# A change to a kernel

A Trainium2 kernel in raw Bass. Each change is traced through the code before it is run; then its result is given, and at the end why.

## The inputs

From the reference program:

~~~python
kernel_name = 'mk_seq_postln_d2_jaxref_r8_7576e4'
~~~

The reference program's inputs, by name, type and shape:

~~~text
L0_attn_x: float32 [2, 1024, 128]
L0_attn_W_K: float32 [16, 64, 128]
L0_attn_W_Q: float32 [16, 64, 128]
L0_attn_W_V: float32 [16, 64, 128]
L0_attn_W_O: float32 [128, 1024]
L0_ffn_W_r: float32 [128, 128]
L0_ffn_W_k: float32 [128, 128]
L0_ffn_W_v: float32 [128, 128]
L0_ffn_mu_r: float32 [128]
L0_ffn_mu_k: float32 [128]
L1_attn_bv_q: float32 [16, 8]
L1_attn_bv_k: float32 [16, 8]
L1_attn_bv_v: float32 [16, 8]
L1_ffn_Wr: float32 [128, 8]
L1_ffn_br: float32 [8]
L1_ffn_W1: float32 [8, 128, 128]
L1_ffn_b1: float32 [8, 128]
L1_ffn_W2: float32 [8, 128, 128]
L1_ffn_b2: float32 [8, 128]
~~~

## The kernel

This version passes the check below. Parts that the changes do not touch are left out, as marked.

~~~python
from contextlib import ExitStack
import concourse.bass as bass
from concourse import mybir
ALU = mybir.AluOpType
ACT = mybir.ActivationFunctionType
AX = mybir.AxisListType
F32 = mybir.dt.float32
F32R = mybir.dt.float32r
BF16 = mybir.dt.bfloat16
P = 128
B = 2
T = 1024
NB = T // P
HALF = 512
# ... lines 15 to 17 left out
SLOTS = 3
# ... lines 19 to 26 left out
    return what not in ("k", "q", "v") or s <= (STEPS - 3 if what == "v" else STEPS - 2)
def slots_of():
    at, users, free = {}, {}, 0
    before = {}
    fills = [(-1, "q"), (-1, "k"), (-2, "v"), (-1, "v")]
    fills += [(s, what) for s in range(STEPS) for what in TILES if has(s, what)]
    for fill in fills:
        wide = 2 if isinstance(fill[1], tuple) and fill[1][0] >= 4 else 1
        at[fill] = [(free + n) % SLOTS for n in range(wide)]
        before[fill] = [(users[slot], n) for n, slot in enumerate(at[fill]) if slot in users]
        for n, slot in enumerate(at[fill]):
# ... lines 38 to 43 left out
def turn(n, what):
    return n * 2 + 1 + "qk".index(what)
def place(s, i):
    return s * NB + PLACE[i]
def softmax_attention(nc, psum, x_t, w_kq, w_v, tril, z_t, wo, w_o, w_o_loaded):
    with ExitStack() as ctx:
        def sb(name, shape, dt=F32):
            return ctx.enter_context(nc.sbuf_tensor("a0_" + name, shape, dt))
        def sem(name):
            return ctx.enter_context(nc.semaphore("a0_" + name))
        tiles = [psum[:, 2 * n * HALF:2 * (n + 1) * HALF] for n in range(SLOTS)]
# ... lines 55 to 68 left out
        row_sum = sb("sum", [P, 2, NB])
# ... lines 70 to 83 left out
        high_ready = sem("high_ready")
        low_ready = sem("low_ready")
        v_ready = sem("v_ready")
        scores_ready = sem("scores_ready")
# ... lines 88 to 96 left out
        def tile_of(s, what, n=0):
            return tiles[SLOT_AT[s, what][n]]
        def scored(s, what, i, h):
# ... lines 100 to 102 left out
            col = h * HALF + sum((j + 1) * P for j in what[:what.index(i)])
# ... lines 104 to 106 left out
        def _(sp):
# ... lines 108 to 117 left out
        def _(pe):
# ... lines 119 to 137 left out
            def scores(s, what):
                par = s % 2
                for i in what:
                    keys = slice(i * P, (i + 1) * P)
                    out = [scored(s, what, i, h) for h in range(2)]
                    pieces = PIECES[i] if i >= 4 else [(0, 0, (i + 1) * P)]
                    for n, (col, q0, width) in enumerate(pieces):
                        cut = slice(col - pieces[0][0], col - pieces[0][0] + width)
                        for k_part, q_part in ((k_hi, q_hi), (k_hi, q_lo), (k_lo, q_hi)):
                            for h in range(2):
                                rows = slice(h * DH0, (h + 1) * DH0)
                                m = pe.matmul(out[h][:, cut], k_part[par][rows, keys], q_part[par][rows, q0:q0 + width],
                                              start=(k_part is k_hi and q_part is q_hi), stop=(k_part is k_lo))
                                if k_part is k_lo and n == len(pieces) - 1:
                                    m.then_inc(scores_ready, 1)
            def weigh(s, i):
                pe.wait_ge(v_scaled_ready, place(s, i) + 1)
                if PLACE[i] == 0 and s > 0:
                    pe.wait_ge(z_copied, s)
                w = (i + 1) * P
                for c0, c1 in ((0, min(w, HALF)), (HALF, w)):
                    if c1 <= c0:
                        continue
                    for h in range(2):
                        m = pe.matmul(z_acc[h * DH0:(h + 1) * DH0, c0:c1], v_scaled[i][:, h, :],
                                      e[h][i][:, c0:c1], start=(PLACE[i] == 0),
                                      stop=True, skip_group_check=True)
                m.then_inc(z_steps, 1)
# ... lines 166 to 173 left out
            def fill(s, what):
# ... lines 175 to 208 left out
        def _(act):
# ... lines 210 to 216 left out
            def values(v):
                act.wait_ge(v_psum, v + 1)
                first = v - v % 2
# ... lines 220 to 261 left out
        def _(dve):
            def low(n, what):
# ... lines 264 to 268 left out
                else:
                    nc.vector.scalar_tensor_tensor(q_lo[n % 2][:, :], tile[:, :], -DH0 ** -0.5, q_hi[n % 2][:, :].bitcast(F32),
                                                   ALU.mult, ALU.subtract).then_inc(low_ready, 1)
            def minimum(s, what, i):
                w = (i + 1) * P
                weighed_before(dve, s, i)
                for h in range(2):
                    dve.wait_ge(scores_ready, number(s, what[-1], h) + 1)
# ... lines 277 to 283 left out
            def split_x(b):
                dve.wait_ge(x_high_ready, b + 1)
                nc.vector.tensor_tensor(x_lo[:, b * T:(b + 1) * T], x_raw[b], x_hi[:, b * T:(b + 1) * T].bitcast(F32),
                                        ALU.subtract).then_inc(x_low_ready, 1)
            nc.vector.memset(masks[:, 0:T - P], 0.0).then_inc(masks_ready, 1)
            dve.wait_ge(w_high_ready, 1)
            nc.vector.tensor_tensor(w_lo[:, 0:2 * P], w_raw[:, 0:2 * P], w_hi[:, 0:2 * P].bitcast(F32),
                                    ALU.subtract).then_inc(w_low_ready, 1)
            split_x(0)
            dve.wait_ge(w_high_ready, 2)
            nc.vector.tensor_tensor(wv_lo[:, :], wv_raw, wv_hi[:, :].bitcast(F32), ALU.subtract).then_inc(w_low_ready, 1)
            dve.wait_ge(tril_loaded, 16)
            nc.vector.tensor_scalar(masks[:, T - P:T], tril_raw, -1e30, 1e30, ALU.mult, ALU.add).then_inc(masks_ready, 1)
# ... lines 297 to 300 left out
            nc.vector.tensor_tensor(w_lo[:, 2 * P:], w_raw[:, 2 * P:], w_hi[:, 2 * P:].bitcast(F32),
                                    ALU.subtract).then_inc(w_low_ready, 1)
# ... lines 303 to 328 left out
        def _(pool):
            def scale_values(s, i):
# ... lines 331 to 335 left out
                nc.gpsimd.tensor_tensor(v_scaled[i][:, :, :], v_all[:, at:at + P].rearrange("p (h d) -> p h d", h=2),
                                        row_rec[:, i, :].unsqueeze(2).broadcast_to([P, 2, DH0]), ALU.mult).then_inc(v_scaled_ready, 1)
# ... lines 338 to 340 left out
GB = HALF // P
GROUPS = B * NB // GB
# ... lines 343 to 360 left out
def norm_apply(nc, dve, norm, g, y, out, ready):
# ... lines 362 to 365 left out
    for j in range(GB):
        last = nc.vector.tensor_scalar(out[:, j, :], y[:, j, :], moments[:, j, 0:1], std[:, j:j + 1],
                                       ALU.subtract, ALU.mult)
    last.then_inc(ready, 1)
H1 = 16
# ... lines 371 to 396 stand in the diff
        def sem(name):
# ... lines 398 to 404 stand in the diff
        x2 = sb("x2", [P, B * NB, P])
        work = sb("work", [P, 8 * T])
        FREE = iter(range(0, QUADS * T, HALF))
        def in_work(width=HALF):
# ... lines 409 to 412 left out
        gate = [in_work() for _ in range(2)]
        y1 = [blocks(in_work()) for _ in range(2)]
        y2 = [blocks(in_work()) for _ in range(2)]
        k_act = in_work()
# ... lines 417 to 433 stand in the diff
        setup_done = sem("setup_done")
        out_ready = sem("out_ready")
# ... lines 436 to 445 left out
        y1_ready = sem("y1_ready")
        gated_ready = sem("gated_ready")
# ... lines 448 to 469 stand in the diff
        steps_done = sem("steps_done")
        masked_ready = sem("masked_ready")
        rows_ready = sem("rows_ready")
        y3_ready = sem("y3_ready")
        norm1 = norm_buffers(sb, sem, "norm1")
        norm2 = norm_buffers(sb, sem, "norm2")
# ... lines 476 to 551 stand in the diff
            def project(g, half):
                for j in range(half * GB // 2, (half + 1) * GB // 2):
                    n = g * GB + j
                    for pair in range(PAIRS):
# ... lines 556 to 585 left out
            pe.wait_ge(w_o_loaded, 16)
# ... lines 587 to 589 left out
            project(1, 1)
            transpose1(0)
# ... lines 592 to 598 stand in the diff
            project(3, 0)
            transpose2(0)
# ... lines 601 to 606 left out
            value(2)
            receptance_and_key(3)
# ... lines 609 to 661 stand in the diff
            def transposed1(g):
                act.wait_ge(x1t_psum, g + 1)
                b, t0 = g // 2, g % 2 * HALF
                nc.scalar.activation(x1t[:, b, 1 + t0:1 + t0 + HALF], bank_b[g], ACT.Copy).then_inc(x1t_ready, 1)
# ... lines 666 to 668 left out
                for n, c in ((0, OMR), (1, OMK)):
                    nc.scalar.activation(mixed[n][g % 2], x1t[:, b, t0:t0 + HALF], ACT.Identity,
                                         scale=cols[:, c:c + 1]).then_inc(prev_ready, 1)
            def relu_and_gates(g):
# ... lines 673 to 675 left out
                nc.scalar.activation(k_act, bank_a[g], ACT.Relu).then_inc(relu_ready, 1)
                act.wait_ge(rk_psum, 2 * g + 2)
# ... lines 678 to 688 stand in the diff
            norm_root(nc, act, norm1, 1, eps[:, :])
            relu_and_gates(0)
            transposed1(1)
# ... lines 692 to 722 stand in the diff
        @block.vector
        def _(dve):
            def sign(out, x, tmp, n):
# ... lines 726 to 728 left out
                nc.vector.tensor_tensor(out, out, tmp, ALU.subtract).then_inc(signs_ready, 1)
# ... lines 730 to 739 left out
            def mix(g):
                b, t0 = g // 2, g % 2 * HALF
                for n, c in ((0, MU_R), (1, MU_K)):
                    dve.wait_ge(prev_ready, 2 * g + n + 1)
                    nc.vector.scalar_tensor_tensor(mixed[n][g % 2], x1t[:, b, 1 + t0:1 + t0 + HALF], cols[:, c:c + 1],
                                                   mixed[n][g % 2], ALU.mult, ALU.add).then_inc(mixed_in, 1)
            def activate_key(g):
                dve.wait_ge(relu_ready, g + 1)
                nc.vector.tensor_tensor(k_act, bank_a[g], k_act, ALU.mult).then_inc(k_act_ready, 1)
            def residual2(g):
# ... lines 750 to 753 left out
                nc.vector.tensor_tensor(y2[g % 2], blocks(bank_a[g]), blocks(gate[g % 2]), ALU.mult).then_inc(gated_ready, 1)
                dve.wait_ge(gated_ready, g + 1)
                nc.vector.tensor_tensor(y2[g % 2], y2[g % 2], x1[:, rows(g), :], ALU.add).then_inc(y2_ready, 1)
                dve.wait_ge(y2_ready, g + 1)
# ... lines 758 to 780 stand in the diff
            nc.vector.tensor_tensor(cols[:, SS:SS + 1], cols[:, SQ:SQ + 1], cols[:, SK:SK + 1], ALU.mult).then_inc(setup_done, 1)
            dve.wait_ge(x_loaded, 16)
            residual1(0)
            apply1(0)
# ... lines 785 to 790 stand in the diff
            residual1(2)
# ... lines 792 to 833 stand in the diff
            def move(s, n):
                j, c = n // QUAD, n % QUAD
# ... lines 836 to 842 stand in the diff
                                      ).then_inc(rows_ready, 1)
            def residual3(s):
                dve.wait_ge(rows_ready, s * MOVES + MOVES)
                b, h0 = s // (QUADS // B), s % (QUADS // B) * (QUAD * DH1)
                x2_part, y3_part = (x[:, bass.ds(b * NB, NB), bass.ds(h0, QUAD * DH1)].rearrange("p n (j d) -> p n j d", j=QUAD)
                                    for x in (x2, y3))
                nc.vector.tensor_tensor(y3_part, out_rows, x2_part, ALU.add).then_inc(y3_ready, 1)
            def statistics3(g):
                dve.wait_ge(y3_ready, (g // (GROUPS // B) + 1) * (QUADS // B))
# ... lines 852 to 894 stand in the diff
PAD = 96
def expert_buffers(nc, ctx, z_t, consts, w_router, b_router, w1, b1, w2, b2):
    def sb(name, shape, dt=F32):
        return ctx.enter_context(nc.sbuf_tensor("e_" + name, shape, dt))
    x = {"consts": sb("consts", [P, 3 * P + E1]), "consts_dram": consts,
         "w_router": sb("wr", [P, 32]), "b_router": sb("br", [P, E1]),
         "w1": z_t[:, 14 * T:15 * T], "w2": z_t[:, 15 * T:16 * T].rearrange("p (e d) -> p e d", e=E1), "b1": sb("b1", [P, E1]),
         "b2": sb("b2", [PAD, GB * P]),
         "w1_hi": sb("w1_hi", [P, E1 * P], F32R), "w1_lo": sb("w1_lo", [P, E1 * P], F32R)}
# ... lines 904 to 907 left out
def mixture_of_experts(nc, ctx, psum, experts, z_t, y3, acc_read, x3_ready, norm3, out):
    N = B * NB
    def sb(name, shape, dt=F32):
        return ctx.enter_context(nc.sbuf_tensor("e_" + name, shape, dt))
    def sem(name):
        return ctx.enter_context(nc.semaphore("e_" + name))
# ... lines 914 to 927 left out
    consts_f = experts["consts"]
    ident = consts_f[:, P:2 * P]
    wr, br, b1s, b2s, w2s = (experts[name] for name in ("w_router", "b_router", "b1", "b2", "w2"))
    w1_hi, w1_lo = experts["w1_hi"], experts["w1_lo"]
# ... lines 932 to 938 stand in the diff
    gxt_hi, gxt_lo = two("gxt_hi", [P, HALF], F32R), two("gxt_lo", [P, HALF], F32R)
    x3 = y3
    x3t = [in_z_t() for _ in range(2)]
# ... lines 942 to 963 left out
    routed = [sem(f"routed{g}") for g in range(GROUPS)]
# ... lines 965 to 984 left out
    stored = [sem(f"stored{g}") for g in range(GROUPS)]
    norm4 = norm_buffers(sb, sem, "norm4")
    def sync_program(sp):
        for g in range(GROUPS):
            sp.wait_ge(final_ready, g + 1)
            sp.dma_start(out[:, rows(g), :], final[:, rows(g), :]).then_inc(stored[g], 16)
        for g in range(GROUPS):
            sp.wait_ge(stored[g], 16)
# ... lines 993 to 998 left out
    def tensor_program(pe):
        def turn_x3(g):
            pe.wait_ge(x3_ready, g + 1)
# ... lines 1002 to 1017 left out
        def places(g):
# ... lines 1019 to 1021 left out
            for back in range(1, GB):
                m = pe.matmul(at[:, back:GB, :], ones[:, :], chosen[g][:, 0:GB - back, :], start=False, stop=True,
                              skip_group_check=True)
            if g >= 1:
                pe.wait_ge(earlier_ready, g)
                m = pe.matmul(at, ones[:, :], earlier[g % 2][:, :].unsqueeze(1).broadcast_to([P, GB, E1]), start=False, stop=True,
                              skip_group_check=True)
# ... lines 1029 to 1075 left out
        for step in range(GROUPS * E1):
# ... lines 1077 to 1129 left out
        for step in range(GROUPS * E1):
# ... lines 1131 to 1150 left out
    def vector_program(dve):
        def wide(x):
            return x[:, :].unsqueeze(2).broadcast_to([P, GB, E1])
        def statistics3(g):
            if g >= 2:
                dve.wait_ge(x3_ready, g - 1)
            norm_statistics(nc, dve, norm3, g, y3[:, rows(g), :])
        def apply3(g):
            norm_apply(nc, dve, norm3, g, y3[:, rows(g), :], x3[:, rows(g), :], x3_ready)
        def choose(g):
# ... lines 1161 to 1176 left out
        def scale(g):
# ... lines 1178 to 1185 left out
            nc.vector.tensor_tensor(gx[p][:, :, :], x3[:, rows(g), :], gate[p][:, :].unsqueeze(2).broadcast_to([P, GB, P]),
                                    ALU.mult).then_inc(gx_ready, 1)
# ... lines 1188 to 1199 left out
        def weigh(g):
            p = g % 2
            dve.wait_ge(places_psum, g + 1)
            nc.vector.tensor_scalar(placed[p][:, :, :], places_bank[g % 2], float(CAPACITY), None,
                                    ALU.is_lt).then_inc(routed[g], 1)
            dve.wait_ge(routed[g], 8)
            nc.vector.tensor_tensor(placed[p][:, :, :], placed[p][:, :, :], chosen[g][:, :, :], ALU.mult).then_inc(routed[g], 1)
            dve.wait_ge(routed[g], 9)
            nc.vector.tensor_tensor(weight[g][:, 0:GB * E1].rearrange("p (j e) -> p j e", j=GB), placed[p][:, :, :],
                                    wide(gate[p]), ALU.mult).then_inc(weight_ready, 1)
        def low_part(g):
            dve.wait_ge(gxt_high, g + 1)
            nc.vector.tensor_tensor(gxt_lo[g % 2][:, :], turned_bank[g % 2], gxt_hi[g % 2][:, :].bitcast(F32),
                                    ALU.subtract).then_inc(gxt_ready, 1)
# ... lines 1214 to 1249 left out
        for step in range(GROUPS * E1):
# ... lines 1251 to 1271 left out
        statistics4(GROUPS - 1)
        apply4(GROUPS - 1)
# ... lines 1274 to 1296 stand in the diff
    from concourse.bass_utils import run_bass_kernel_spmd
    x = {name: np.asarray(value) for name, value in inputs.items()}
    def rows(y):
# ... lines 1300 to 1305 stand in the diff
        "w_kq": heads[0:2].reshape(2, PAIRS, P, P).transpose(1, 3, 0, 2).reshape(PAIRS * P, 2 * P),
        "w_v": heads[2].reshape(PAIRS // 2, 2 * P, P).transpose(0, 2, 1).reshape(PAIRS // 2 * P, 2 * P),
        "w_o": x["L0_attn_W_O"].reshape(P, PAIRS, P).transpose(2, 1, 0),
# ... lines 1309 to 1314 stand in the diff
        "w1": x["L1_ffn_W1"].transpose(1, 0, 2),
        "b1": x["L1_ffn_b1"].T,
        "w2": x["L1_ffn_W2"].transpose(1, 0, 2),
        "b2": x["L1_ffn_b2"],
        "consts": np.concatenate([np.tril(np.ones((P, P))), np.eye(P), np.triu(np.ones((P, P))),
                                  np.tile(np.arange(e1, 0, -1), (P, 1))], axis=1).astype(np.float32),
# ... lines 1321 to 1329 left out
~~~

## The check

Each version is built for the chip and then run in the instruction-level simulator with its race detector on. The run must end, and the outputs must be finite and agree with the reference within bounds. A version can fail by a data race, a semaphore race, a deadlock, NaN or inf, wrong values, a read of memory that it has not written, or a refusal by the build. The simulator fills memory that was never written with NaN and refuses most reads of bytes that still belong to an earlier tile. The race detector takes semaphore waits and drains, with what follows from them, as order. Queue order serves between TensorE's matmuls and transposes, except in the row-tile case below; on another engine it does not order a compute instruction's write after an earlier compute instruction's read, whatever the distance. It also counts as data races, when nothing orders them, two engines on one PSUM bank and 32-partition quadrant, reads included; two matmuls from different row tiles of one tiling mode into one bank and quadrant; and two Pool instructions in which different Q7 cores both read or both write the same 16 partitions, the cores being counted from each operand's start partition. A wait on an engine's compute instruction covers its earlier compute instructions. Most reads of SBUF or PSUM bytes last written under another tensor's name are refused, padding included.

## Change 1, to the kernel above

~~~diff
--- before.py
+++ after.py
@@ -371,26 +371,33 @@
 DH1 = 8
 QUAD = 4
 QUADS = B * H1 // QUAD
-PARTS = 3
-STACK = 96
-BLOCK_STEPS = [[0], [1], [2], [3], [4, 5], [6, 7]]
-KEY_PIECES = {0: [(0, 0, 512), (512, 512, 512)], 1: [(128, 128, 384), (512, 512, 512)],
-              2: [(256, 256, 256), (512, 512, 512)], 3: [(384, 384, 128), (512, 512, 512)],
-              4: [(512, 512, 512)], 5: [(128, 640, 384)], 6: [(0, 768, 256)], 7: [(256, 896, 128)]}
-SPAN = [(0, 1024), (128, 1024), (256, 1024), (384, 1024), (128, 1024), (0, 384)]
-RING1 = 3
-NS = len(BLOCK_STEPS)
-NT = NS * QUAD
-WEIGH_BEHIND = (5, 6)
-TURN_AT = (22, 5)
+PARTS = 4
+ROWS = PARTS * DH1
+CUTS = [[(0, 0, 512)], [(0, 512, 512)], [(3, 384, 128), (1, 128, 384)], [(1, 512, 512)], [(2, 256, 256), (6, 768, 256)],
+        [(2, 512, 512)], [(3, 512, 512)], [(4, 512, 512)], [(7, 896, 128), (5, 640, 384)]]
+NT = len(CUTS)
+DIAGONALS = {0: 128, 2: 128, 4: 256, 7: 128, 8: 128}
+LOW_HALF_DONE = 4
+RING1 = 6
+BEHIND = 2
 MOVES = QUAD * QUAD
-PREPARE_AT = 12
-STATISTICS_AT = (10, 13)
-SPLIT_AT = (5, 8)
-def pieces_at(at):
-    return [(back, k, p) for back in (1, 0) for k in range(NS) for p in range(2)
-            if (k + 1) * QUAD - 1 + WEIGH_BEHIND[p] - back * NT == at]
-def mix_and_sigmoid_attention(nc, psum, x_rows, wo, w_o_loaded, w_rkv, columns, sign_v, z_t, q_parts, k_parts, y3, acc_read, x3_ready, norm3, experts, last_part):
+FILLS = [[(0, 0), (0, 1)], [(1, 0), (1, 1)], [(2, 0), (2, 1)], "q", [(3, 0)], [(3, 1)], "k", [(4, 0)], [(4, 1)],
+         [(5, 0), (5, 1)], [(6, 0), (6, 1)], [(7, 0), (7, 1)], [(8, 0), (8, 1)]]
+def sigmoid_slots():
+    at, before, users, free = {}, {}, {}, 0
+    fills = [(-1, "q"), (-1, "k")]
+    fills += [(s, unit) for s in range(QUADS) for what in FILLS for unit in ([what] if what in ("q", "k") else what)
+              if unit not in ("q", "k") or s < QUADS - 1]
+    for fill in fills:
+        slot = free % SLOTS
+        at[fill] = slot
+        if slot in users:
+            before[fill] = users[slot]
+        users[slot] = fill
+        free += 1
+    return at, before
+SIGMOID_SLOT_AT, SIGMOID_USED_BEFORE = sigmoid_slots()
+def mix_and_sigmoid_attention(nc, psum, x_rows, wo, w_o_loaded, w_rkv, columns, sign_v, choices, z_t, y3, acc_read, x3_ready, norm3, experts, last_part):
     with ExitStack() as ctx:
         def sb(name, shape, dt=F32):
             return ctx.enter_context(nc.sbuf_tensor("m_" + name, shape, dt))
@@ -398,7 +405,7 @@
             return ctx.enter_context(nc.semaphore("m_" + name))
         bank_a = [psum[:, g * HALF:(g + 1) * HALF] for g in range(GROUPS)]
         bank_b = [psum[:, (GROUPS + g) * HALF:(GROUPS + g + 1) * HALF] for g in range(GROUPS)]
-        tiles = [psum[:, 2 * n * HALF:2 * (n + 1) * HALF] for n in range(SLOTS)]
+        slots = [psum[:, 2 * n * HALF:2 * (n + 1) * HALF] for n in range(SLOTS)]
         acc = psum[:, 2 * SLOTS * HALF:]
         def blocks(x):
             return x.rearrange("p (j d) -> p j d", j=GB)
@@ -417,17 +424,18 @@
         rest = in_work()
         squares = work[:, 0:T]
         out_rows = work[:, T:T + NB * QUAD * DH1].rearrange("p (n j d) -> p n j d", n=NB, j=QUAD)
-        a = [[z_t[:, (j * RING1 + n) * T:(j * RING1 + n + 1) * T] for n in range(RING1)] for j in range(QUAD)]
+        a = [z_t[:, n * 2 * T:(n + 1) * 2 * T].rearrange("p (j q) -> p j q", j=QUAD) for n in range(RING1)]
         w3 = sb("w3", [P, 3, P])
         cols = sb("cols", [P, 8])
         sv = sb("sv", [P, P])
         sign_tmp = k_act[:, 0:P]
         x1t = sb("x1t", [P, B, T + 1])
         eps = sb("eps", [P, 1])
-        parts = [sb(f"part{n}", [P, B * T], BF16) for n in range(PARTS)]
-        signed = [sb(f"signed{n}", [P, B * T], BF16) for n in range(PARTS)]
-        q_stack = [sb(f"q{n}", [STACK, QUAD, T], BF16) for n in range(2)]
-        k_stack = [sb(f"k{n}", [STACK, QUAD, T], BF16) for n in range(2)]
+        xt_hi, xt_lo = sb("xt_hi", [P, B * T], F32R), sb("xt_lo", [P, B * T], F32R)
+        q_stack = [sb(f"q{n}", [P, T], F32R) for n in range(2)]
+        k_stack = [sb(f"k{n}", [P, T], F32R) for n in range(2)]
+        choice = sb("choice", [P, QUAD, 2, 2, P])
+        choose = sb("choose", [P, QUAD, 2, 2, P], F32R)
         values = [sb(f"v{n}", [P, NB, QUAD, 32]) for n in range(2)]
         x_loaded = sem("x_loaded")
         small_loaded = sem("small_loaded")
@@ -448,22 +456,17 @@
         y2_ready = sem("y2_ready")
         x2_ready = sem("x2_ready")
         x2t_psum = sem("x2t_psum")
-        high_ready = sem("high_ready")
-        rest_ready = sem("rest_ready")
-        mid_ready = sem("mid_ready")
-        parts_ready = sem("parts_ready")
-        signed_ready = sem("signed_ready")
-        parts_stored = [sem(f"parts_stored{b}") for b in range(B)]
+        x2t_high = sem("x2t_high")
+        split_ready = sem("split_ready")
         signs_half = sem("signs_half")
         signs_ready = sem("signs_ready")
-        zeroed = sem("zeroed")
         b2_zeroed = sem("b2_zeroed")
         experts_loaded = sem("experts_loaded")
         w1_high = sem("w1_high")
         values_zeroed = sem("values_zeroed")
-        first_queries = sem("first_queries")
-        first_keys = sem("first_keys")
-        stacked = [sem(f"stacked{n}") for n in range(2)]
+        choose_ready = sem("choose_ready")
+        stack_psum = sem("stack_psum")
+        stack_ready = sem("stack_ready")
         values_ready = sem("values_ready")
         scores_ready = sem("scores_ready")
         attn_ready = sem("attn_ready")
@@ -476,76 +479,35 @@
         ident, from_key_on = experts["consts"][:, P:2 * P], experts["consts"][:, 2 * P:3 * P]
         EXPERT_LOADS = len(experts["loads"])
         MU_R, MU_K, SQ, SK, OMR, OMK, SS = range(7)
-        LOADS = 2 * PARTS * PARTS * 16
         block = ctx.enter_context(nc.Block())
-        def first(s):
-            return isinstance(s, int) and s == 0
         def rows(g):
             return slice(g * GB, (g + 1) * GB)
         def tokens(g):
             return slice(g * HALF, (g + 1) * HALF)
-        def stack_loads(s):
-            h0, b = s % (QUADS // B) * (QUAD * DH1), s // (QUADS // B)
-            for n in range(PARTS):
-                for c in range(PARTS):
-                    yield (slice((n * PARTS + c) * DH1, (n * PARTS + c + 1) * DH1),
-                           q_parts[n, bass.ds(h0, QUAD * DH1), bass.ds(b * T, T)].rearrange("(j d) t -> d j t", j=QUAD),
-                           k_parts[c, bass.ds(h0, QUAD * DH1), bass.ds(b * T, T)].rearrange("(j d) t -> d j t", j=QUAD))
+        def tile_number(s, t):
+            return s * NT + t
+        def masks_done(s, t):
+            return s * len(DIAGONALS) + sum(at <= t for at in DIAGONALS)
         @block.sync
         def _(sp):
             sp.dma_start(x1[:, :, :], x_rows).then_inc(x_loaded, 16)
             sp.dma_start(cols[:, 0:4], columns).then_inc(small_loaded, 16)
+            sp.dma_start(choice[:, :, :, :, :], choices).then_inc(small_loaded, 16)
             sp.dma_start(sv[:, :], sign_v.partition_broadcast(P)).then_inc(small_loaded, 16)
             sp.dma_start(experts["consts"][:, :], experts["consts_dram"]).then_inc(small_loaded, 16)
             sp.dma_start(w3[:, :, :], w_rkv).then_inc(small_loaded, 16)
-            def store(g):
-                stored = parts_stored[g // (GROUPS // B)]
-                sp.wait_ge(parts_ready, g + 1)
-                for n in range(PARTS):
-                    sp.dma_start(q_parts[n, :, tokens(g)], parts[n][:, tokens(g)]).then_inc(stored, 16)
-                sp.wait_ge(signed_ready, (g + 1) * PARTS)
-                for n in range(PARTS):
-                    sp.dma_start(k_parts[n, :, tokens(g)], signed[n][:, tokens(g)]).then_inc(stored, 16)
-            def load(s, par):
-                for r, q_src, k_src in stack_loads(s):
-                    sp.dma_start(q_stack[par][r, :, :], q_src).then_inc(stacked[par], 16)
-                    sp.dma_start(k_stack[par][r, :, :], k_src).then_inc(stacked[par], 16)
-            STORES = GROUPS // B * 2 * PARTS * 16
-            store(0)
-            store(1)
-            sp.wait_ge(zeroed, 4)
-            sp.wait_ge(parts_stored[0], STORES)
-            for r, q_src, _ in stack_loads(0):
-                sp.dma_start(q_stack[0][r, :, :], q_src).then_inc(first_queries, 16)
-            store(2)
-            store(3)
-            load(1, 1)
             sp.wait_ge(b2_zeroed, 2)
             sp.wait_ge(out_ready, GROUPS)
             for dst, src in experts["loads"]:
                 sp.dma_start(dst, src).then_inc(experts_loaded, 16)
-            sp.wait_ge(parts_stored[1], STORES)
-            def body(s, par):
-                sp.wait_ge(scores_ready, (s - 1) * NT)
-                load(s, par)
-            with sp.Fori(1, QUADS // 2) as u:
-                body(u * 2, 0)
-                body(u * 2 + 1, 1)
             last_part["sync"](sp)
         @block.gpsimd
         def _(pool):
             nc.gpsimd.memset(experts["b2"][:, :], 0.0).then_inc(b2_zeroed, 1)
             nc.gpsimd.memset(experts["w_router"][:, :], 0.0).then_inc(b2_zeroed, 1)
-            pool.wait_ge(b2_zeroed, 2)
-            for n in range(2):
-                nc.gpsimd.memset(q_stack[n][64:STACK, :, :], 0.0).then_inc(zeroed, 1)
-                nc.gpsimd.memset(k_stack[n][64:STACK, :, :], 0.0).then_inc(zeroed, 1)
-            pool.wait_ge(zeroed, 4)
             for n in range(2):
                 nc.gpsimd.memset(values[n][:, :, :, :], 0.0).then_inc(values_zeroed, 1)
-            pool.wait_ge(parts_stored[0], GROUPS // B * 2 * PARTS * 16)
-            for r, _, k_src in stack_loads(0):
-                pool.dma_start(k_stack[0][r, :, :], k_src).then_inc(first_keys, 16)
+            pool.wait_ge(small_loaded, 16 * 5)
             last_part["gpsimd"](pool)
         @block.tensor
         def _(pe):
@@ -592,7 +554,7 @@
             project(2, 0)
             receptance_and_key(0)
             value(0)
-            pe.wait_ge(small_loaded, 16 * 4)
+            pe.wait_ge(small_loaded, 16 * 5)
             transpose1(1)
             project(2, 1)
             receptance_and_key(1)
@@ -609,53 +571,73 @@
             value(3)
             transpose2(2)
             transpose2(3)
-            def scores(s, par, at):
-                k, j = at // QUAD, at % QUAD
-                tile = tiles[at % SLOTS]
-                if not (first(s) and at < SLOTS):
-                    pe.wait_ge(attn_ready, s * NT + (at - SLOTS + 1))
-                for i in BLOCK_STEPS[k]:
-                    keys = k_stack[par][:, j, i * P:(i + 1) * P]
-                    for col, q0, width in KEY_PIECES[i]:
-                        m = pe.matmul(tile[:, col:col + width], keys, q_stack[par][:, j, q0:q0 + width], start=True, stop=True)
-                m.then_inc(scores_ready, 1)
-            def weigh(s, par, k, piece):
-                if k == 0 and piece == 0:
+            def slot_free(s, unit):
+                if (s, unit) not in SIGMOID_USED_BEFORE:
+                    return
+                t, user = SIGMOID_USED_BEFORE[s, unit]
+                if user in ("q", "k"):
+                    pe.wait_ge(stack_ready, (t + 1) * 2 + 1 + "qk".index(user))
+                else:
+                    pe.wait_ge(attn_ready, tile_number(t, user[0]) * 2 + user[1] + 1)
+            def stack(s, what):
+                slot_free(s - 1, what)
+                out = slots[SIGMOID_SLOT_AT[s - 1, what]]
+                b, hq, c = s // (QUADS // B), s % (QUADS // B), "qk".index(what)
+                for c0 in (0, HALF):
+                    at = slice(b * T + c0, b * T + c0 + HALF)
+                    pe.matmul(out[:, c0:c0 + HALF], choose[:, hq, c, 0, :], xt_hi[:, at], start=True, stop=False)
+                    m = pe.matmul(out[:, c0:c0 + HALF], choose[:, hq, c, 1, :], xt_lo[:, at], start=False, stop=True)
+                m.then_inc(stack_psum, 1)
+            def scores(s, units):
+                for unit in units:
+                    slot_free(s, unit)
+                t = units[0][0]
+                heads = [2 * pair + h for _, pair in units for h in range(2)]
+                col = 0
+                for i, q0, width in CUTS[t]:
+                    for j in heads:
+                        r = slice(j * ROWS, (j + 1) * ROWS)
+                        c0 = j % 2 * HALF + col
+                        m = pe.matmul(slots[SIGMOID_SLOT_AT[s, (t, j // 2)]][:, c0:c0 + width], k_stack[s % 2][r, i * P:(i + 1) * P],
+                                      q_stack[s % 2][r, q0:q0 + width], start=True, stop=True)
+                        if j % 2 and (i, q0, width) == CUTS[t][-1]:
+                            m.then_inc(scores_ready, 1)
+                    col += width
+            def weigh(s, t):
+                if t == 0:
                     pe.wait_ge(values_ready, s + 1)
-                if k == 0 and first(s):
-                    pe.wait_ge(parts_ready, GROUPS)
-                elif k == 0:
-                    pe.wait_ge(acc_read[piece], s)
-                if piece == 0:
-                    pe.wait_ge(masked_ready, s * NT + (k + 1) * QUAD)
-                i, (col, q0, width) = [(i, cut) for i in BLOCK_STEPS[k] for cut in KEY_PIECES[i]][piece]
-                for j in range(QUAD):
-                    m = pe.matmul(acc[32 * j:32 * j + 32, q0:q0 + width], values[par][:, i, j, :],
-                                  a[j][k % RING1][:, col:col + width], start=(i == 0), stop=True,
-                                  skip_group_check=True)
-                if piece == 1:
-                    m.then_inc(steps_done, 1)
-            def body(s, par):
-                if first(s):
-                    pe.wait_ge(first_queries, LOADS // 2)
-                    pe.wait_ge(first_keys, LOADS // 2)
-                else:
-                    pe.wait_ge(stacked[par], s * (LOADS // 2) + (LOADS // 2 if par else 0))
-                for at in range(NT):
-                    scores(s, par, at)
-                    for back, k, piece in pieces_at(at):
-                        if not (back and first(s)):
-                            weigh(s - back, (par + back) % 2, k, piece)
-            pe.wait_ge(zeroed, 4)
-            body(0, 0)
-            with pe.Fori(0, QUADS // 2 - 1) as u:
-                body(u * 2 + 1, 1)
-                body(u * 2 + 2, 0)
-            body(QUADS - 1, 1)
-            for at in range(NT):
-                for back, k, piece in pieces_at(at):
-                    if back:
-                        weigh(QUADS - 1, 1, k, piece)
+                    pe.wait_ge(acc_read[0], s)
+                if t == 1:
+                    pe.wait_ge(acc_read[1], s)
+                n = tile_number(s, t)
+                pe.wait_ge(attn_ready, 2 * n + 2)
+                if t in DIAGONALS:
+                    pe.wait_ge(masked_ready, masks_done(s, t))
+                col = 0
+                for i, q0, width in CUTS[t]:
+                    for j in range(QUAD):
+                        m = pe.matmul(acc[32 * j:32 * j + 32, q0:q0 + width], values[s % 2][:, i, j, :],
+                                      a[n % RING1][:, j, col:col + width], start=(i == 0), stop=True, skip_group_check=True)
+                    col += width
+                m.then_inc(steps_done, 1)
+            pe.wait_ge(choose_ready, 2)
+            pe.wait_ge(split_ready, GROUPS)
+            stack(0, "q")
+            stack(0, "k")
+            for s in range(QUADS):
+                pe.wait_ge(stack_ready, 2 * s + 2)
+                for what in FILLS:
+                    if what in ("q", "k"):
+                        if s < QUADS - 1:
+                            stack(s + 1, what)
+                        continue
+                    scores(s, what)
+                    t, pair = what[-1]
+                    if pair == 1 and tile_number(s, t) >= BEHIND:
+                        n = tile_number(s, t) - BEHIND
+                        weigh(n // NT, n % NT)
+            for t in range(NT - BEHIND, NT):
+                weigh(QUADS - 1, t)
             last_part["tensor"](pe)
         @block.scalar
         def _(act):
@@ -678,11 +660,9 @@
                 if g >= 2:
                     act.wait_ge(gated_ready, g - 1)
                 nc.scalar.activation(gate[g % 2], bank_b[g], ACT.Sigmoid).then_inc(gate_ready, 1)
-            def high_parts(g):
+            def split_high(g):
                 act.wait_ge(x2t_psum, g + 1)
-                nc.scalar.activation(parts[0][:, tokens(g)], bank_b[g], ACT.Copy).then_inc(high_ready, 1)
-                act.wait_ge(rest_ready, g + 1)
-                nc.scalar.activation(parts[1][:, tokens(g)], rest, ACT.Copy).then_inc(mid_ready, 1)
+                nc.scalar.activation(xt_hi[:, tokens(g)], bank_b[g], ACT.Copy).then_inc(x2t_high, 1)
             act.wait_ge(setup_done, 1)
             norm_root(nc, act, norm1, 0, eps[:, :])
             transposed1(0)
@@ -692,31 +672,29 @@
             norm_root(nc, act, norm2, 0, eps[:, :])
             norm_root(nc, act, norm1, 2, eps[:, :])
             relu_and_gates(1)
-            high_parts(0)
+            split_high(0)
             transposed1(2)
             norm_root(nc, act, norm2, 1, eps[:, :])
             norm_root(nc, act, norm1, 3, eps[:, :])
             relu_and_gates(2)
-            high_parts(1)
+            split_high(1)
             transposed1(3)
             norm_root(nc, act, norm2, 2, eps[:, :])
             relu_and_gates(3)
             norm_root(nc, act, norm2, 3, eps[:, :])
-            high_parts(2)
-            high_parts(3)
-            def body(s):
-                for k in range(NS):
-                    for j in range(QUAD):
-                        at = k * QUAD + j
-                        act.wait_ge(scores_ready, s * NT + (at + 1))
-                        if not (first(s) and k < RING1) and j == 0:
-                            act.wait_ge(steps_done, s * NS + (k - RING1 + 1))
-                        c0, c1 = SPAN[k]
-                        nc.scalar.activation(a[j][k % RING1][:, c0:c1], tiles[at % SLOTS][:, c0:c1], ACT.Sigmoid,
-                                             scale=4.0 * DH1 ** -0.5).then_inc(attn_ready, 1)
-            body(0)
-            with act.Fori(1, QUADS) as s:
-                body(s)
+            split_high(2)
+            split_high(3)
+            def attention(s, t, pair):
+                n = tile_number(s, t)
+                act.wait_ge(scores_ready, 2 * n + pair + 1)
+                if pair == 0 and n >= RING1:
+                    act.wait_ge(steps_done, n - RING1 + 1)
+                nc.scalar.activation(a[n % RING1][:, 2 * pair:2 * pair + 2, :], slots[SIGMOID_SLOT_AT[s, (t, pair)]], ACT.Sigmoid,
+                                     scale=4.0 * DH1 ** -0.5).then_inc(attn_ready, 1)
+            for s in range(QUADS):
+                for t in range(NT):
+                    for pair in range(2):
+                        attention(s, t, pair)
             norm_root(nc, act, norm3, 0, eps[:, :])
             norm_root(nc, act, norm3, 1, eps[:, :])
             last_part["scalar"](act)
@@ -758,23 +736,14 @@
                 norm_statistics(nc, dve, norm2, g, y2[g % 2])
             def apply2(g):
                 norm_apply(nc, dve, norm2, g, y2[g % 2], x2[:, rows(g), :], x2_ready)
-            def low_parts(g):
-                dve.wait_ge(high_ready, g + 1)
-                if g >= 1:
-                    dve.wait_ge(parts_ready, g)
-                nc.vector.tensor_tensor(rest, bank_b[g], parts[0][:, tokens(g)], ALU.subtract).then_inc(rest_ready, 1)
-                dve.wait_ge(mid_ready, g + 1)
-                nc.vector.tensor_tensor(parts[2][:, tokens(g)], rest, parts[1][:, tokens(g)],
-                                        ALU.subtract).then_inc(parts_ready, 1)
-            def signed_parts(g):
-                dve.wait_ge(parts_ready, g + 1)
-                for n in range(PARTS):
-                    nc.vector.tensor_scalar(signed[n][:, tokens(g)], parts[n][:, tokens(g)], cols[:, SS:SS + 1], None,
-                                            ALU.mult).then_inc(signed_ready, 1)
+            def split_low(g):
+                dve.wait_ge(x2t_high, g + 1)
+                nc.vector.tensor_tensor(xt_lo[:, tokens(g)], bank_b[g], xt_hi[:, tokens(g)].bitcast(F32),
+                                        ALU.subtract).then_inc(split_ready, 1)
             nc.vector.memset(eps[:, :], EPS)
             for b in range(B):
                 nc.vector.memset(x1t[:, b, 0:1], 0.0)
-            dve.wait_ge(small_loaded, 16 * 4)
+            dve.wait_ge(small_loaded, 16 * 5)
             nc.vector.tensor_scalar(cols[:, OMR:OMK + 1], cols[:, MU_R:MU_K + 1], -1.0, 1.0, ALU.mult, ALU.add)
             sign(sv[:, :], sv[:, :], sign_tmp, 0)
             sign(cols[:, SQ:SK + 1], cols[:, SQ:SK + 1], sign_tmp[:, 0:2], 1)
@@ -785,6 +754,9 @@
             mix(0)
             residual1(1)
             activate_key(0)
+            for c in range(2):
+                nc.vector.tensor_scalar(choose[:, :, c, :, :], choice[:, :, c, :, :], 1.0 if c == 0 else cols[:, SS:SS + 1], None,
+                                        ALU.mult).then_inc(choose_ready, 1)
             apply1(1)
             residual2(0)
             mix(1)
@@ -792,42 +764,45 @@
             apply2(0)
             activate_key(1)
             apply1(2)
-            low_parts(0)
+            split_low(0)
             mix(2)
-            signed_parts(0)
             residual2(1)
             residual1(3)
             apply2(1)
             activate_key(2)
             apply1(3)
-            low_parts(1)
-            signed_parts(1)
+            split_low(1)
             mix(3)
             residual2(2)
             activate_key(3)
             apply2(2)
             residual2(3)
             apply2(3)
-            low_parts(2)
-            low_parts(3)
-            signed_parts(2)
-            signed_parts(3)
+            split_low(2)
+            split_low(3)
             def prepare(s, par):
                 b, h0 = s // (QUADS // B), s % (QUADS // B) * (QUAD * DH1)
                 nc.vector.tensor_tensor(values[par][:, :, :, 0:DH1],
                                         x2[:, bass.ds(b * NB, NB), bass.ds(h0, QUAD * DH1)].rearrange("p n (j d) -> p n j d", j=QUAD),
                                         sv[:, bass.ds(h0, QUAD * DH1)].rearrange("p (j d) -> p j d", j=QUAD)
                                         .unsqueeze(1).broadcast_to([P, NB, QUAD, DH1]), ALU.mult).then_inc(values_ready, 1)
-            def mask(s, at):
-                k, j = at // QUAD, at % QUAD
-                dve.wait_ge(attn_ready, s * NT + (at + 1))
-                for i in BLOCK_STEPS[k]:
-                    diagonal = a[j][k % RING1][:, KEY_PIECES[i][0][0]:KEY_PIECES[i][0][0] + P]
-                    m = nc.vector.tensor_tensor(diagonal, diagonal, from_key_on, ALU.mult)
-                m.then_inc(masked_ready, 1)
+            def mask(s, t):
+                n, step = tile_number(s, t), DIAGONALS[t]
+                dve.wait_ge(attn_ready, 2 * n + 2)
+                count = 2 if len(CUTS[t]) == 2 else 1
+                diagonals = a[n % RING1][:, :, 0:count * step].rearrange("p j (c w) -> p j c w", c=count)[:, :, :, 0:P]
+                nc.vector.tensor_tensor(diagonals, diagonals,
+                                        from_key_on.unsqueeze(1).unsqueeze(1).broadcast_to([P, QUAD, count, P]),
+                                        ALU.mult).then_inc(masked_ready, 1)
+            def stacked(s, what):
+                dve.wait_ge(stack_psum, 2 * s + 1 + "qk".index(what))
+                if s >= 2:
+                    dve.wait_ge(scores_ready, tile_number(s - 2, NT - 1) * 2 + 2)
+                source = slots[SIGMOID_SLOT_AT[s - 1, what]]
+                nc.vector.tensor_copy((q_stack if what == "q" else k_stack)[s % 2][:, :], source).then_inc(stack_ready, 1)
             def turn(s, half):
-                dve.wait_ge(steps_done, s * NS + (NS if half else NB // 2))
-                if half == 0 and not first(s):
+                dve.wait_ge(steps_done, tile_number(s, NT - 1 if half else LOW_HALF_DONE) + 1)
+                if half == 0 and s > 0:
                     dve.wait_ge(rows_ready, s * MOVES)
                 cut = slice(half * HALF, (half + 1) * HALF)
                 nc.vector.transpose(squares[:, cut], acc[:, cut]).then_inc(acc_read[half], 1)
@@ -836,7 +811,7 @@
                 if n == 0:
                     dve.wait_ge(acc_read[0], s + 1)
                     dve.wait_ge(acc_read[1], s + 1)
-                    if not first(s):
+                    if s > 0:
                         dve.wait_ge(y3_ready, s)
                 nc.vector.tensor_copy(out_rows[32 * c:32 * c + 32, :, j, :],
                                       squares[32 * j:32 * j + 32, :].rearrange("p (n c d) -> p n c d", n=NB, c=QUAD)[:, :, c, 0:DH1]
@@ -852,43 +827,46 @@
                 norm_statistics(nc, dve, norm3, g, y3[:, rows(g), :])
             def apply3(g):
                 norm_apply(nc, dve, norm3, g, y3[:, rows(g), :], y3[:, rows(g), :], x3_ready)
-            def body(s, par):
-                last = isinstance(s, int) and s == QUADS - 1
-                for at in range(NT):
-                    mask(s, at)
-                    if not first(s):
-                        if at == TURN_AT[1]:
-                            turn(s - 1, 1)
-                        if TURN_AT[1] < at <= TURN_AT[1] + MOVES:
-                            move(s - 1, at - TURN_AT[1] - 1)
-                        if at == NT - 1:
-                            residual3(s - 1)
-                    if at == TURN_AT[0]:
-                        turn(s, 0)
-                    if last and at in STATISTICS_AT:
-                        statistics3(STATISTICS_AT.index(at))
-                    if last and at == SPLIT_AT[0]:
-                        dve.wait_ge(experts_loaded, 16 * EXPERT_LOADS)
-                        nc.vector.tensor_copy(experts["w1_hi"][:, :], experts["w1"][:, :]).then_inc(w1_high, 1)
-                    if last and at == SPLIT_AT[1]:
-                        dve.wait_ge(w1_high, 1)
-                        nc.vector.tensor_tensor(experts["w1_lo"][:, :], experts["w1"][:, :],
-                                                experts["w1_hi"][:, :].bitcast(F32), ALU.subtract)
-                    if at == PREPARE_AT and not last:
-                        prepare(s + 1, 1 - par)
+            def finish(s):
+                for n in range(MOVES):
+                    move(s, n)
+                residual3(s)
             dve.wait_ge(values_zeroed, 2)
             prepare(0, 0)
-            body(0, 0)
-            with dve.Fori(0, QUADS // 2 - 1) as u:
-                body(u * 2 + 1, 1)
-                body(u * 2 + 2, 0)
-            body(QUADS - 1, 1)
+            stacked(0, "q")
+            stacked(0, "k")
+            for s in range(QUADS):
+                last = s == QUADS - 1
+                mask(s, 0)
+                mask(s, 2)
+                if s > 0:
+                    turn(s - 1, 1)
+                if not last:
+                    stacked(s + 1, "q")
+                if last:
+                    dve.wait_ge(experts_loaded, 16 * EXPERT_LOADS)
+                    nc.vector.tensor_copy(experts["w1_hi"][:, :], experts["w1"][:, :]).then_inc(w1_high, 1)
+                mask(s, 4)
+                if not last:
+                    stacked(s + 1, "k")
+                if s > 0:
+                    finish(s - 1)
+                if last:
+                    statistics3(0)
+                    dve.wait_ge(w1_high, 1)
+                    nc.vector.tensor_tensor(experts["w1_lo"][:, :], experts["w1"][:, :],
+                                            experts["w1_hi"][:, :].bitcast(F32), ALU.subtract)
+                mask(s, 7)
+                turn(s, 0)
+                if not last:
+                    prepare(s + 1, (s + 1) % 2)
+                if last:
+                    statistics3(1)
+                mask(s, 8)
             apply3(0)
             apply3(1)
             turn(QUADS - 1, 1)
-            for n in range(MOVES):
-                move(QUADS - 1, n)
-            residual3(QUADS - 1)
+            finish(QUADS - 1)
             last_part["vector"](dve)
 E1 = 8
 CAPACITY = B * T // E1
@@ -932,7 +910,7 @@
     upto = sb("upto", [P, P], BF16)
     ones = sb("ones", [P, P], BF16)
     eps = sb("eps", [P, 1])
-    free = iter(range(0, QUAD * RING1 * T, HALF))
+    free = iter(range(0, RING1 * 2 * T, HALF))
     def in_z_t(width=HALF):
         starts = [next(free) for _ in range(width // HALF)]
         return z_t[:, starts[0]:starts[0] + width]
@@ -1274,23 +1252,21 @@
     return {"sync": sync_program, "gpsimd": gpsimd_program, "tensor": tensor_program, "scalar": scalar_program,
             "vector": vector_program}
 def build(nc, a, out):
-    q_parts = nc.dram_tensor("q_parts", (PARTS, P, B * T), BF16, kind="Internal").ap()
-    k_parts = nc.dram_tensor("k_parts", (PARTS, P, B * T), BF16, kind="Internal").ap()
     with ExitStack() as ctx:
         psum = ctx.enter_context(nc.psum_tensor("psum", [P, 8 * HALF], F32))
         z_t = ctx.enter_context(nc.sbuf_tensor("z_t", [P, STEPS * T], F32))
         wo = ctx.enter_context(nc.sbuf_tensor("wo", [P, PAIRS, P], F32))
         w_o_loaded = ctx.enter_context(nc.semaphore("w_o_loaded"))
         softmax_attention(nc, psum, a["x_t"], a["w_kq"], a["w_v"], a["consts"][:, 0:P], z_t, wo, a["w_o"], w_o_loaded)
-        y3 = z_t[:, QUAD * RING1 * T:QUAD * RING1 * T + B * T].rearrange("p (n d) -> p n d", d=P)
+        y3 = z_t[:, RING1 * 2 * T:RING1 * 2 * T + B * T].rearrange("p (n d) -> p n d", d=P)
         experts = expert_buffers(nc, ctx, z_t, a["consts"], a["w_router"], a["b_router"], a["w1"], a["b1"], a["w2"], a["b2"])
         x3_ready = ctx.enter_context(nc.semaphore("x3_ready"))
         acc_read = [ctx.enter_context(nc.semaphore(f"acc_read{n}")) for n in range(2)]
         norm3 = norm_buffers(lambda name, shape: ctx.enter_context(nc.sbuf_tensor(name, shape, F32)),
                              lambda name: ctx.enter_context(nc.semaphore(name)), "norm3")
         last_part = mixture_of_experts(nc, ctx, psum, experts, z_t, y3, acc_read, x3_ready, norm3, out)
-        mix_and_sigmoid_attention(nc, psum, a["x_rows"], wo, w_o_loaded, a["w_rkv"], a["columns"], a["sign_v"], z_t,
-                                  q_parts, k_parts, y3, acc_read, x3_ready, norm3, experts, last_part)
+        mix_and_sigmoid_attention(nc, psum, a["x_rows"], wo, w_o_loaded, a["w_rkv"], a["columns"], a["sign_v"], a["choices"], z_t,
+                                  y3, acc_read, x3_ready, norm3, experts, last_part)
 def kernel(**inputs):
     import numpy as np
     import concourse.bacc as bacc
@@ -1300,6 +1276,14 @@
         return y.reshape(-1, P, y.shape[-1]).transpose(1, 0, 2)
     heads = np.stack([x["L0_attn_W_K"], x["L0_attn_W_Q"], x["L0_attn_W_V"]])
     e1 = x["L1_ffn_W1"].shape[0]
+    choices = np.zeros((QUAD, QUAD, DH1, QUAD, 2, 2, QUAD, PARTS, DH1), np.float32)
+    for hq in range(QUAD):
+        for j in range(QUAD):
+            for d in range(DH1):
+                for c in range(PARTS):
+                    choices[hq, j, d, hq, 0, c // 2, j, c, d] = 1.0
+                    choices[hq, j, d, hq, 1, c % 2, j, c, d] = 1.0
+    choices = choices.reshape(P, QUAD, 2, 2, P)
     arrays = {
         "x_t": x["L0_attn_x"].transpose(0, 2, 1).reshape(B * P, T),
         "x_rows": rows(x["L0_attn_x"]),
@@ -1309,6 +1293,7 @@
         "w_rkv": np.stack([x["L0_ffn_W_r"].T, x["L0_ffn_W_k"].T, x["L0_ffn_W_v"].T], axis=1),
         "columns": np.stack([x["L0_ffn_mu_r"], x["L0_ffn_mu_k"], x["L1_attn_bv_q"].reshape(-1),
                              x["L1_attn_bv_k"].reshape(-1)], axis=1),
+        "choices": choices,
         "sign_v": x["L1_attn_bv_v"].reshape(-1),
         "w_router": x["L1_ffn_Wr"],
         "b_router": x["L1_ffn_br"],
~~~

### Trace

**Step 1. Inventory, in diff order.**
- Constants: PARTS 4, ROWS 32, nine CUTS tiles, RING1 6, BEHIND 2, and a slot table built by `sigmoid_slots`.
- PSUM: `slots` are banks 0-1, 2-3 and 4-5; `acc` is banks 6-7.
- SBUF: `a` is six rings of 2T in `z_t`. `xt_hi/xt_lo`, F32R stacks, `choice` and `choose` are new; the bf16 parts are gone.
- Semaphores: `x2t_high`, `split_ready`, `choose_ready`, `stack_psum` and `stack_ready` replace the parts, stored and stacked ones.
- Sync: one more small load; stores, stack loads and loops are removed.
- Pool: stack memsets and DMAs are removed; a `small_loaded` wait is added.
- Tensor: `stack`, `scores` and `weigh` are unrolled.
- Scalar: `split_high` and `attention`.
- Vector: `split_low`, `choose`, `mask`, `stacked`, `finish` and a new order.
- Build/kernel: no DRAM scratch; `choices` array.

**Step 2. Space.** Removed per partition: 6×4096 + 4×8192 = 57344 bytes. Added: xt 16384, stacks 16384, choice and choose 16384 = 49152. SBUF use shrinks. In `z_t`, `a` ends at 12T, y3 is 12T..14T and w1/w2 are 14T..16T, exactly the old boundaries.

**Step 3. Tile coverage.** Every CUTS entry sums to 512 columns. Key block 0 gets queries 0-1024 (t0, t1), block 1 128-1024 (t2, t3), block 2 256-1024 (t4, t5), block 3 384-1024 (t2, t6), block 4 512 on (t7), 5 640 on (t8), 6 768 on (t4), 7 896 on (t8). Diagonals: t0 column 0; t2 columns 0 and 128 (step 128); t4 0 and 256 (step 256); t7 0; t8 0 and 128. DIAGONALS gives the same. `from_key_on` is triu: 1 where query ≥ key.

**Step 4. Do start flags spoil a sum?** `start=(i == 0)` is t0 into bank 6 and t1 into bank 7, each head in its own quadrant. The Trainium skill's PSUM page makes the cleared region one bank × the quadrants written, so t0 and t1 do not touch each other. All later tiles accumulate. Bank 6 gets its last addition in t4, which is LOW_HALF_DONE.

**Step 5. Stack values.** The first axis of `choices` is (hq, j, d) = 128 features; the last is (j, c, d), placing head j in rows 32j..32j+31. q takes high for c=0,1 and low for 2,3; k takes high for 0,2 and low for 1,3. Summing over 32 rows gives all four products. Each stack element selects one high or low number, k's scaled by `cols[:, SS]`, as the old signed parts were. Precision should hold.

**Step 6. Is SS visible to the `choose` write?** It is written earlier on the same engine. `mix(0)` waits on `prev_ready`, raised by ScalarE after `act.wait_ge(setup_done, 1)`, so an order exists. `choice` is covered by `small_loaded` at 80: five DMAs, all five required, so no partial count can satisfy a wait.

**Step 7. Slots.** Fill order: q→0, k→1, (0,0)→2, (0,1)→0, (1,0)→1, (1,1)→2, (2,0)→0, (2,1)→1, q of s=1→2, (3,0)→0, (3,1)→1, k→2, (4,0)→0. `(0,(0,1))` waits `stack_ready` 1, and `(1,0)` waits 2. `(1,1)` reuses (0,0): waits `attn_ready` 1, its exact increment. `(5,0)` reuses k: `(0+1)*2+1+1` = 4, the k copy for s=1. Each reuse names its own reader.

**Step 8. Row tiles in one bank?** Heads 0 and 1 go to the two banks of one slot, heads 2 and 3 to another, so a bank holds one row tile per fill. A later fill with another row tile first waits for ScalarE's read, which waited for the earlier matmuls. The row starts 0/32/64/96 are legal positions. For two-cut tiles the increment is on the last cut of j=1 and j=3, after both banks of that pair.

**Step 9. Old PSUM readers.** The `parts_ready` wait is gone. `pe.wait_ge(split_ready, GROUPS)` comes after `split_low(3)`, behind which lie the readers of `bank_a` and `bank_b` on VectorE; `x2t_high` carries ScalarE's. Banks 0-7 are free by then.

**Step 10. Ring.** n=6 waits `steps_done` 1, i.e. weigh 0; n=71 waits 66, i.e. weigh 65. `mask` waits `attn_ready` 2n+2, and `weigh` waits for both that and `masks_done`: (0,0)→1, (0,8)→5, (7,8)→40. Mask order 0,2,4,7,8 fits.

**Step 11. Deadlock, middle trip s=3.** TensorE: t0, weigh(2,7); t1, weigh(2,8); t2, weigh(3,0); stack q; t3, weigh(3,1); stack k; t4. VectorE: mask 0, mask 2, turn(2,1), copy q, mask 4, copy k, finish(2), mask 7, turn(3,0), prepare(4), mask 8. weigh(3,1) needs `acc_read[1]` 3, from turn(2,1), which needs only weigh(2,8). Stack k sits in q's slot and waits for the q copy, which precedes mask 4. t4 reuses the t3 slots, so mask 4 needs no k copy; (5,0) needs it, after mask 4. turn(3,0) needs weigh(3,4), issued after t6. Next trip's `stack_ready` is met. No cycle.

**Step 12. Overwrites.** `stacked(s)` waits for `scores_ready` through tile (s-2, 8) before rewriting parity s%2: s=2 waits 18. `prepare(s+1)` follows turn(s-1,1), whose wait covers every weigh of s-1, the last readers of those values. `squares` low is guarded by `rows_ready` s*16, the high half by the earlier such wait. turn(s,0) reads bank 6 while t5..t8 write only bank 7.

**Step 13. Removed Pool waits.** The wait on `b2_zeroed` stood before memsets starting at partition 64. The remaining printed memsets all start at partition 0, so each core keeps its own 16 partitions. The wait on stored parts also implied loaded constants; `pool.wait_ge(small_loaded, 16 * 5)` now supplies that. The expert Pool program is left out.

**Step 14. Tail.** TensorE enters the expert part after all weighs, so `attn_ready` 144 covers slot reads; `acc_read` still ends at 8 per half. statistics3(0) needs `y3_ready` 4, and 7 are done. w1 loads keep `out_ready`. Final turn, moves and residual use counts 72, 128 and 8.

**Step 15. Operand forms.** `attention` writes [P,2,512] from [P,1024]: equal counts, contiguous on both sides, but of different rank; the Trainium skill does not say a builder refuses it. The mask uses three free dims, as the existing values product does. The `choice` DMA is five-dimensional but contiguous. No printed line makes any of these illegal.

**Step 16. Weighing.** No fault follows from the printed lines. The riskiest new access is the rewrite of `q_stack`/`k_stack` beside running scores, closed by `dve.wait_ge(scores_ready, tile_number(s - 2, NT - 1) * 2 + 2)`. The residual risk is a shape check at build. The forecast is a pass.

Verdict before the run: it passes the check (chance of passing: 80 in 100).

### Result

The version passed the check. It also gave the right result on a Trainium2 chip.

## Why change 1 passed

A near version read memory that it had not written, or went out of bounds:

~~~text
RuntimeError: Attempt to read data for sbuf tensor e_consts (id: 51) accessed memory that's potentially conflicting with
  - a0_x_hi (line 51, 
~~~

From that version to this one:

~~~diff
--- before.py
+++ after.py
@@ -508,4 +508,5 @@
             for n in range(2):
                 nc.gpsimd.memset(values[n][:, :, :, :], 0.0).then_inc(values_zeroed, 1)
+            pool.wait_ge(small_loaded, 16 * 5)
             last_part["gpsimd"](pool)
         @block.tensor
~~~

The easiest place to break was GpSimd's entry into the expert part. The old program held it with `pool.wait_ge(parts_stored[0], ...)`. That semaphore came from stores waiting on `parts_ready`, raised by VectorE after its `small_loaded` wait, so the constants had landed. The change deletes the scratch tensors and this wait. The values memsets need no load, so nothing printed would hold GpSimd until `experts["consts"]` arrives.

`pool.wait_ge(small_loaded, 16 * 5)` restores the order: five DMAs add 16 each, so 80 means all have landed, whatever order they finish in. The near version differs only by this line. Its message reports a read of `e_consts` whose bytes may still belong to `a0_x_hi`, the refusal of bytes last written under another tensor's name. The message names no engine; from the differing line, the reader is likely a GpSimd instruction in the left-out expert program. The rule is the check's. The Trainium skill's DMA page adds that only the full increment shows landed data, so on a chip the near version could read stale constants (not run).

Elsewhere, `dve.wait_ge(scores_ready, tile_number(s - 2, NT - 1) * 2 + 2)` guards the stack rewrites, and `slot_free` waits for each slot's own reader.

The trace in hindsight. The forecast was right. Step 13 decided it: it saw that the deleted stored-parts wait also implied loaded constants, and named the line that replaces it. It rested partly on the left-out expert GpSimd program, as it said. The pass settles step 15's doubt: the build takes the [P,2,512] output from a [P,1024] input and the other new operand forms. It also confirms the absence of a deadlock in step 11, and the chip run supports the split precision of step 5.

To carry over. When a change deletes a wait along with the transfers it served, list every load that wait also implied for later code on that engine, and find the line that now orders each one, counted to the full sum of its DMAs.
